# A change to a kernel

A Trainium2 kernel in raw Bass. Each change is traced through the code before it is run; then its result is given, and at the end why.

## The inputs

From the reference program:

~~~python
kernel_name = 'mk_recurrent_d1_jaxref_r8_1e2448'
~~~

The reference program's inputs, by name, type and shape:

~~~text
L0_attn_hidden_states: float32 [2, 512, 512]
L0_attn_in_proj_w: float32 [18560, 512]
L0_attn_conv_w: float32 [10240, 1, 4]
L0_attn_conv_b: float32 [10240]
L0_attn_dt_bias: float32 [128]
L0_attn_D: float32 [128]
L0_attn_norm_w: float32 [8192]
L0_attn_out_proj_w: float32 [512, 8192]
L0_ffn_w1: int32 [5504, 64]
L0_ffn_s1: float32 [11008]
L0_ffn_w2: int32 [5504, 64]
L0_ffn_s2: float32 [11008]
L0_ffn_w3: int32 [5504, 64]
L0_ffn_s3: float32 [11008]
~~~

## The kernel

This version passes the check below. Parts that the changes do not touch are left out, as marked.

~~~python
from contextlib import ExitStack
import concourse.bass as bass
from concourse import mybir
ALU = mybir.AluOpType
ACT = mybir.ActivationFunctionType
F32 = mybir.dt.float32
R32 = mybir.dt.float32r
I32 = mybir.dt.int32
P = 128
SEQS, SEQ, DIM = 2, 512, 512
KT = DIM // P
HEADS, HD = 128, 64
GROUPS, CHUNK = 8, 128
INTER = HEADS * HD
# ... lines 15 to 17 left out
NC = SEQ // CHUNK
TT = SEQS * SEQ // P
CONVS = GCH // P + 2
TILES = GCH // P
BODIES = SEQS * GROUPS
NQ = 4
Q_DT, Q_DEC, Q_CS, Q_CD = range(NQ)
# ... lines 25 to 36 left out
class Body:
    def __init__(self, n, seq, group):
        self.n, self.seq, self.group = n, seq, group
    def plus(self, d):
        m = self.seq + d
        if m == self.seq:
            return self
        return Body(self.n + d, m % SEQS, self.group + m // SEQS if m // SEQS else self.group)
    def exists(self):
        return not isinstance(self.n, int) or 0 <= self.n < BODIES
# ... lines 47 to 68 left out
def by_blocks(t):
    return paired(t) and t % 2 == 1 and t >= TILES - 1
def blocks_before(t):
    return sum(1 for u in range(t) if by_blocks(u))
def group_exists(group):
    return not isinstance(group, int) or 0 <= group < GROUPS
def gate_piece(body, k):
    if body.seq == 1 and k >= 2:
        group, pos = body.group + 1, k - 2
    elif body.seq == 0 and k < 2:
# ... lines 79 to 82 left out
def out_piece(body, k):
    return [(body.group, k)] if body.seq == 0 and body.exists() else []
def bc_piece(body, k):
    nx = body.plus(1)
    first = 3 if nx.seq else 2
# ... lines 88 to 94 left out
def by_head(ap):
    return ap.rearrange("p (c j d) -> p c j d", j=2, d=HD)
def per_token(hp, q, k, chunks):
    return (hp[:, q, k, :].rearrange("p (j c) -> p c j", j=2)[:, 0:chunks, :].unsqueeze(3)
            .broadcast_to((P, chunks, 2, HD)))
def build(nc, x, w_conv, w_gate, w_out, w_dt, conv_p, norm_p, head_p, consts, w1q, w1s, w3q, w3s,
# ... lines 101 to 108 left out
    with ExitStack() as ctx:
        def sem(name):
            return ctx.enter_context(nc.semaphore(name))
# ... lines 112 to 143 left out
        hp = [alloc(main, f"hp{h}", [NQ, TILES, 2 * NC]) for h in range(2)]
# ... lines 145 to 173 left out
        xdt = [alloc(main, "xdt0", [NC * P]), xdt1]
# ... lines 175 to 193 left out
        small_in = sem("small_in")
        wdt_in = sem("wdt_in")
        bn_done = sem("bn_done")
        lnr_done = sem("lnr_done")
        xn_done = sem("xn_done")
        xnt_done = sem("xnt_done")
        xnhi_done = sem("xnhi_done")
        xnlo_done = sem("xnlo_done")
        wdt_s = sem("wdt_s")
        wdtlo_s = sem("wdtlo_s")
        dtp_done = sem("dtp_done")
        pick_done = sem("pick_done")
        dmm_done = sem("dmm_done")
        dc_done = sem("dc_done")
        pa = sem("pa")
        pd = sem("pd")
        dt_done, wg_done = sem("dt_done"), sem("wg_done")
        qt_tr = sem("qt_tr")
        qt_ev = sem("qt_ev")
        cs_out = [sem(f"cs_out{b}") for b in range(SEQS)]
        e_out = [sem(f"e_out{b}") for b in range(SEQS)]
        hp0_ev = sem("hp0_ev")
        hp_out = sem("hp_out")
        init_p = sem("init_p")
        rawx_in = [sem(f"rawx_in{i}") for i in range(2)]
        rawb_in = sem("rawb_in")
        rawg_in = sem("rawg_in")
        gate0_in = [sem(f"gate0_in{i}") for i in range(4)]
        rawo_in = sem("rawo_in")
        hp_in = [sem(f"hp_in{i}") for i in range(2)]
        row_in = [sem(f"row_in{i}") for i in range(LM_BUFS)]
        ec_in = [sem(f"ec_in{i}") for i in range(2)]
        whi_x, whi_b, whi_g, whi_o = sem("whi_x"), sem("whi_b"), sem("whi_g"), sem("whi_o")
        ws_o = sem("ws_o")
        wlo_x, wlo_b, wlo_g, wlo_o = sem("wlo_x"), sem("wlo_b"), sem("wlo_g"), sem("wlo_o")
        xp_done, bp_done = sem("xp_done"), sem("bp_done")
        tap0_x, tap0_b = sem("tap0_x"), sem("tap0_b")
        taps_x, taps_b = sem("taps_x"), sem("taps_b")
        xs_done, bs_done = sem("xs_done"), sem("bs_done")
        gate_done = sem("gate_done")
        gev_done = sem("gev_done")
        gs_done = sem("gs_done")
        gm_mm, gm_done = sem("gm_mm"), sem("gm_done")
        bt_mm, bt_done = sem("bt_mm"), sem("bt_done")
# ... lines 238 to 243 stand in the diff
        yd_done, yo_done = sem("yd_done"), sem("yo_done")
        st_mm, st0_done, st1_done, st_done = sem("st_mm"), sem("st0_done"), sem("st1_done"), sem("st_done")
        y1_done, t0_done, add_done, yg_done = sem("y1_done"), sem("t0_done"), sem("add_done"), sem("yg_done")
        hi_done, lo_done, sq_done, sqa_done = sem("hi_done"), sem("lo_done"), sem("sq_done"), sem("sqa_done")
        o_done = sem("o_done")
        zero_done = sem("zero_done")
        acc_done = sem("acc_done")
        mamba_out = sem("mamba_out")
        q_in = [[sem(f"q_in{i}{k}") for k in range(Q_BUFS[i])] for i in range(3)]
        sh_in = sem("sh_in")
        nib_done = [sem(f"nib_done{i}") for i in range(3)]
        val_done = [sem(f"val_done{i}") for i in range(3)]
        fhi_done = [sem(f"fhi_done{i}") for i in range(3)]
        flo_done = [sem(f"flo_done{i}") for i in range(3)]
        up_done = sem("up_done")
        fs_done = sem("fs_done")
        fm_done = sem("fm_done")
        hhi_done = sem("hhi_done")
        hlo_done = sem("hlo_done")
        dn_done = sem("dn_done")
        g_done = sem("g_done")
        r1_done = sem("r1_done")
        r2_done = sem("r2_done")
        s_in = [sem(f"s_in{i}") for i in range(2)]
        o_out = [sem(f"o_out{i}") for i in range(2)]
        def sums(body):
            return ps_x if body.is_number(BODIES - 1) else ps_g
        half = [slice(NC * b, NC * (b + 1)) for b in range(SEQS)]
        def token_steps(eng, b):
            eng.wait_ge(pa, (N_SOFT + N_EXPS) * b + N_SOFT)
            eng.wait_ge(pd, N_PD * b + 1)
            eng.tensor_tensor(qt[Q_DT][:, half[b], :], qt[Q_DT][:, half[b], :], ecs[:, half[b], :],
                              ALU.add).then_inc(dt_done, 1)
            eng.wait_ge(dt_done, 3 * b + 1)
            eng.tensor_scalar(qt[Q_DT][:, half[b], :], qt[Q_DT][:, half[b], :], DT_MIN, DT_MAX, ALU.max,
                              ALU.min).then_inc(dt_done, 1)
            eng.wait_ge(dt_done, 3 * b + 2)
            eng.tensor_scalar(qt[Q_CD][:, half[b], :], qt[Q_DT][:, half[b], :], heads[:, 2:3], None,
                              ALU.mult).then_inc(dt_done, 1)
        block = ctx.enter_context(nc.Block())
        N_SOFT = 3
        N_EXPS = NC + 1
        N_PD = 1 + NC
        def gate_raw_tile(group, pos):
# ... lines 288 to 293 left out
        def bc_tile(body, i):
            return b_t[:, :] if i == 0 else c_t[:, body.seq, :]
        def bc_raw(body):
            if body.n == 0:
                return lm[3][:, 0:NC, :].rearrange("p c l -> p (c l)")
            return raw_g[:, :] if body.seq else raw_o[:, :]
# ... lines 300 to 303 left out
        def wait_hp(eng, body):
            if body.n == 0:
                eng.wait_ge(hp0_ev, NQ)
            else:
                eng.wait_ge(hp_in[body.seq], 16 * (body.group + body.seq))
# ... lines 309 to 313 left out
        def _(sp):
            for t in range(NC):
                sp.dma_start(x_in[:, t, :], x_t[t]).then_inc(x_in_s[t], 16)
            def load_hp(body):
                wait(sp, st_done, TILES * (body.n - 1))
                sp.dma_start(hp[body.seq][:, :, :, :], hp_d[body.seq, :, :, body.group]).then_inc(hp_in[body.seq], 16)
            def load_rows(body, k):
                bd, kr = at(body, k, 3)
                if bd.exists():
# ... lines 323 to 328 left out
                    sp.dma_start(lm[m % LM_BUFS][:, :, :].rearrange("p (j c) l -> p j (c l)", j=2),
                                 cs_d[bd.seq, GH * bd.group + 2 * kr:GH * bd.group + 2 * kr + 2, :]
                                 .partition_broadcast(P)).then_inc(row_in[m % LM_BUFS], 16)
            def blocks_out(t):
                if by_blocks(t):
                    sp.wait_ge(blk_done, blocks_before(t) + 1)
                    wait(sp, xtok_in, 16 * BLK * blocks_before(t))
                    sp.dma_start(xb_d.rearrange("g i c b j -> (g i) (c b j)"), z[:, 1, :]).then_inc(xb_out, 16)
            def tokens_in(t):
                if by_blocks(t):
                    sp.wait_ge(xb_out, 16 * (blocks_before(t) + 1))
                    sp.wait_ge(yd_done, t - 1)
                    for b in range(BLK):
                        sp.dma_start(xdt[1][32 * b:32 * b + 32, :].rearrange("i (c g j) -> i c g j", c=NC, g=BLK),
                                     xb_d[:, :, :, b].rearrange("g i c j -> i c g j")).then_inc(xtok_in, 16)
            def step(body, k):
# ... lines 345 to 356 left out
                if bd.exists():
# ... lines 358 to 360 left out
                    for j in range(2):
                        sp.dma_start(ec[ke % 2][HD * j:HD * j + HD, :],
                                     e_d[bd.seq, GH * bd.group + 2 * ke + j, CHUNK:SEQ].partition_broadcast(HD)
# ... lines 364 to 378 left out
                for nb, i in bc_piece(body, k + 1):
                    wait(sp, wlo_b, 2 * nb.n + i)
                    if nb.seq:
# ... lines 382 to 445 left out
                load_up(m, k, rows)
                load_down(m - 1, P)
            over_tiles(sp, load_q, 2)
            load_down(MT, MREST)
            for t in range(TT):
                if t == 0:
                    sp.wait_ge(hlo_done, 2 * (MT + 1))
                    sp.wait_ge(mamba_out, 16 * SEQS)
                wait(sp, r2_done, t - 1)
                wait(sp, o_out[t % 2], 16 * (t // 2))
                sp.dma_start(fa[:, t % 2, :], mamba_d[t]).then_inc(s_in[t % 2], 16)
                sp.dma_start(q_s[t % 2][0][:, :], x_t[t]).then_inc(s_in[t % 2], 16)
                if t:
                    store_out(sp, t - 1)
            store_out(sp, TT - 1)
            for k in range(2):
                sp.wait_ge(o_out[k], 16 * (TT // 2 + k))
        @block.tensor
        def _(pe):
            def fp32_chunks(dst, lhs, rhs, chunks):
                for c in chunks:
                    mm = pe.matmul(dst[:, c * P:(c + 1) * P], lhs(c), rhs(c), start=True, stop=True)
                return mm
            def project_bc(bd, i):
                pe.wait_ge(wlo_b, 2 * bd.n + i + 1)
                t = slice(bd.seq * SEQ, (bd.seq + 1) * SEQ)
                split_mm(pe, ps_g[:, :], [
                    (conv_hi[2][:, q, :], conv_lo[2][:, q, :], xn_hi[:, q, t], xn_lo[:, q, t])
                    for q in range(KT)]).then_inc(bp_done, 1)
            def y_off(body, k):
                n = TILES * body.n + k
                pv, kp = at(body, k, -1)
                if pv.exists():
                    pe.wait_ge(st_done, n)
                    pe.wait_ge(y1_done, n - 1 if paired(n) and k % 2 else n)
                    fp32_chunks(ps_y, lambda c: state[:, c - 1, :], lambda c: c_t[:, pv.seq, c * P:(c + 1) * P],
                                range(1, NC)).then_inc(yo_done, 1)
            def conv(body, k):
                bd, kx = at(body, k, 3)
                if bd.exists():
                    m = TILES * bd.n + kx
                    pe.wait_ge(wlo_x, m + 1)
                    wait(pe, taps_x, 3 * m)
                    t = slice(bd.seq * SEQ, (bd.seq + 1) * SEQ)
                    split_mm(pe, ps_a[:, :], [
# ... lines 491 to 497 stand in the diff
                        mm = pe.matmul(dst[HD * j:HD * j + HD, c * P:(c + 1) * P],
                                       xdt[n % 2][:, c * P + HD * j:c * P + HD * j + HD],
                                       lm[n % LM_BUFS][:, NC * j + c, :], start=True, stop=True)
                mm.then_inc(yd_done, 1)
            def two_diags(body, k):
                n = TILES * body.n + k
                pe.wait_ge(t0_done, n)
                diag(n - 1, ps_y)
                if by_blocks(n):
                    pe.wait_ge(st_done, n)
                else:
                    pe.wait_ge(xw_done, n + 1)
                diag(n, ps_x)
            def y_diag(body, k):
                n = TILES * body.n + k
                if body.exists():
                    if n == 0:
                        pe.wait_ge(pa, N_SOFT + N_EXPS + 1)
                        pe.wait_ge(pd, N_PD + 1)
                    wait(pe, t0_done, n)
                    diag(n, ps_y)
                    state_mm(body, k)
            def state_mm(body, k):
                n = TILES * body.n + k
                if body.exists():
                    pe.wait_ge(xw_done, n + 1)
                    if paired(n) and k % 2:
                        pe.wait_ge(y1_done, n + 1)
                    if k == 0:
                        pe.wait_ge(bt_done, body.n + 1)
                    fp32_chunks(ps_x, lambda c: b_tok[:, c, :], lambda c: xw[:, c * P:(c + 1) * P], range(NC - 1)
                                ).then_inc(st_mm, 1)
            def gate_mm(body, k):
                nx = body.plus(1)
                bd, kg = at(body, k, 2)
                if bd.exists():
                    m = TILES * bd.n + kg
                    pe.wait_ge(wlo_g, 8 * bd.group + 4 * (kg // 4) + 4)
                    wait(pe, gev_done, m)
                    if k == 0:
                        pe.wait_ge(bt_done, body.n + 1)
                    if k == 1 and body.exists():
                        wait(pe, rs_done, body.n)
                    if k in (4, 5) and nx.exists():
# ... lines 542 to 544 left out
                    t = slice(bd.seq * SEQ, (bd.seq + 1) * SEQ)
                    o = slice(kg % 4 * P, kg % 4 * P + P)
# ... lines 547 to 549 left out
            def out_mm(body, k):
                n = TILES * body.n + k
                po, ko = at(body, k, -2)
                if po.exists():
# ... lines 554 to 557 left out
                    for c in range(NC):
                        if ko == 0:
                            wait(pe, acc_done, NC * (po.n - 1) + c + 1)
                        o = slice(c * P, (c + 1) * P)
# ... lines 562 to 567 left out
            def extra(body, k):
# ... lines 569 to 574 left out
                if k == 6 and nx.exists():
# ... lines 576 to 578 left out
                    fp32_chunks(ps_g, lambda c: b_t[:, c * P:(c + 1) * P],
                                lambda c: c_t[:, nx.seq, c * P:(c + 1) * P], range(NC)).then_inc(gm_mm, 1)
# ... lines 581 to 586 left out
            def sum_squares(body, k):
                before = body.plus(-1)
                if k == 0 and before.exists():
# ... lines 590 to 603 left out
                    else:
                        pe.wait_ge(sqa_done, (TILES - 1) * BODIES - 1)
                        pe.wait_ge(sq_done, TILES * BODIES)
                        for c in range(NC):
                            o = slice(c * P, (c + 1) * P)
# ... lines 609 to 611 left out
            def turn_x(body, k):
                n = TILES * body.n + k
                bd, k1 = at(body, k, 1)
                if bd.exists() and not by_blocks(n + 1):
# ... lines 616 to 669 left out
            def steps_dt(b, dst):
                t = slice(b * SEQ, (b + 1) * SEQ)
# ... lines 672 to 702 left out
            for j in range(2):
                mm = pe.matmul(ps_x[:, HD * j:HD * j + HD], d_row[:, :], pick[:, j, :], start=True, stop=True)
# ... lines 705 to 724 left out
            def up(m, k, rows, b, i, last=1):
                t = slice(b * SEQ, (b + 1) * SEQ)
# ... lines 727 to 743 left out
            for t in range(TT):
# ... lines 745 to 748 left out
                for h in col_parts(t):
                    dst = bank[4 + t % 4] if h.start == 0 else bank[0]
                    for m, r in enumerate(rows):
# ... lines 752 to 754 left out
                        o = slice(t * P, (t + 1) * P)
# ... lines 756 to 760 left out
        def _(act):
            def round_x(body, k):
                bd, kx = at(body, k, 4)
                if bd.exists():
# ... lines 765 to 767 left out
                    act.activation(conv_hi[kx % 2][:, :, :], raw_x[:, kx % 2, :].rearrange("p (k j) -> p k j", k=KT),
                                   ACT.Copy).then_inc(whi_x, 1)
            def raw_bc(body, k):
                nx = body.plus(1)
                if k in (4, 5) and nx.exists():
# ... lines 773 to 778 left out
                    pos = BC_POS[i]
                    act.activation(bc_tile(nx, i), ps_g[:, :], ACT.Identity, scale=cw_all[:, nx.group, pos, 3:4],
                                   bias=cw_all[:, nx.group, pos, 4:5]).then_inc(tap0_b, 1)
            def round_bc(body, k):
                for bd, i in bc_piece(body, k):
                    act.wait_ge(rawb_in, 16 * (2 * bd.n + i + 1))
                    wait(act, bp_done, 2 * bd.n + i)
                    act.activation(conv_hi[2][:, :, :], bc_raw(bd).rearrange("p (k j) -> p k j", k=KT),
                                   ACT.Copy).then_inc(whi_b, 1)
            def round_gate(body, k):
                for group, pos in gate_piece(body, k):
                    wait_gate_piece(act, group, pos)
                    wait(act, gate_done, 2 * TILES * (group - 1) + TILES + (4 if pos < 4 else 8))
                    act.activation(gate_hi[pos // 4][:, pos % 4, :], raw_g[:, :], ACT.Copy).then_inc(whi_g, 1)
            def round_out(body, k):
                for group, pos in out_piece(body, k):
                    act.wait_ge(rawo_in, 16 * (TILES * group + pos + 1))
                    if body.is_number(0) and pos == 0:
                        act.wait_ge(xnt_done, TT)
                    if body.is_number(0) and pos == 4:
                        for b in range(SEQS):
                            act.wait_ge(cs_out[b], 16)
                            act.wait_ge(e_out[b], 16)
                        act.wait_ge(qt_tr, NQ * SEQS)
                    wait(act, o_done, 2 * TILES * (group - 1) + TILES + pos + 1)
                    if body.is_number(0) and pos == 0:
                        act.wait_ge(small_in, 16 * 4)
                    act.activation(raw_o[:, :], raw_o[:, :], ACT.Copy, scale=nw_all[:, group, pos:pos + 1]
                                   ).then_inc(ws_o, 1)
                    act.wait_ge(ws_o, TILES * group + pos + 1)
                    act.activation(wout_hi[pos // 4][:, pos % 4, :], raw_o[:, :], ACT.Copy).then_inc(whi_o, 1)
            def weights(body, k):
                round_x(body, k)
                raw_bc(body, k)
                round_bc(body, k)
                round_gate(body, k)
                round_out(body, k)
            def work_a(body, k):
                bd, k1 = at(body, k, 1)
                if bd.exists():
                    m = TILES * bd.n + k1
                    if k1 == 0:
                        wait_hp(act, bd)
                    act.wait_ge(min_done, m + 1)
                    for u in range(2 * NC):
# ... lines 824 to 829 stand in the diff
                act.activation(gate[:, kg % 4, :], gate[:, kg % 4, :], ACT.Silu).then_inc(gs_done, 1)
            def silu_x(bd, kx):
                m = TILES * bd.n + kx
                act.wait_ge(taps_x, 3 * m + 3)
                wait(act, y1_done, m - 3)
                act.activation(xt[:, kx % 4, :], z[:, kx % 2, :], ACT.Silu).then_inc(xs_done, 1)
            def gate_raw(body, k):
                bd, kg = at(body, k, 2)
                if bd.exists():
                    m = TILES * bd.n + kg
                    act.wait_ge(gate_done, m + 1)
                    wait(act, yg_done, m - 3)
                    if (m - 4) % TILES:
                        wait(act, sqa_done, (TILES - 1) * ((m - 4) // TILES) + (m - 4) % TILES)
                    act.activation(gate[:, kg % 4, :], gate_bank(body, k)[:, :], ACT.Copy).then_inc(gev_done, 1)
            def silu_bc(nx, i):
                act.wait_ge(taps_b, 3 * (2 * nx.n + i) + 3)
                act.activation(bc_tile(nx, i), bc_tile(nx, i), ACT.Silu).then_inc(bs_done, 1)
            def raw_x_conv(body, k):
                bd, kx = at(body, k, 3)
                if bd.exists():
                    m = TILES * bd.n + kx
                    pos = X_POS[kx]
                    act.wait_ge(xp_done, m + 1)
                    wait(act, xs_done, m - 1)
                    if by_blocks(m - 2):
                        act.wait_ge(xb_out, 16 * (blocks_before(m - 2) + 1))
                    act.activation(z[:, kx % 2, :], ps_a[:, :], ACT.Identity, scale=cw_all[:, bd.group, pos, 3:4],
                                   bias=cw_all[:, bd.group, pos, 4:5]).then_inc(tap0_x, 1)
            def silus(body, k):
                nx = body.plus(1)
                for d in range(2):
                    bd, kg = at(body, k, d)
                    if bd.exists():
                        silu_gate(bd, kg)
                bd, kx = at(body, k, 2)
                if bd.exists():
                    silu_x(bd, kx)
                if k in (4, 6) and nx.exists():
                    silu_bc(nx, k // 2 - 2)
            def late_silu(body, k):
                bd, kx = at(body, k, 3)
                if bd.exists():
                    silu_x(bd, kx)
            def work_b(body, k):
                raw_x_conv(body, k)
                rest(body, k)
            def rest(body, k):
                n = TILES * body.n + k
                if k % 2 == 0:
                    silus(body, k)
                pv, kp = at(body, k, -1)
                gate_first = paired(n) and k % 2
                if gate_first:
                    gate_raw(body, k)
                if pv.exists():
                    act.wait_ge(yg_done, n)
                    wait(act, o_done, n - 2)
                    act.activation(y_hi[:, kp % 2, :], yt[:, kp % 2, :], ACT.Copy).then_inc(hi_done, 1)
                    if kp == 0:
                        wait(act, ss_mm, pv.n)
                        wait(act, sqa_done, (TILES - 1) * pv.n)
                    if pv.is_number(0) and kp == 0:
                        act.wait_ge(pa, 2 * N_SOFT + N_EXPS)
                    act.activation(sq_tile(kp), yt[:, kp % 2, :], ACT.Square, scale=GCH ** -0.5).then_inc(sq_done, 1)
                if not gate_first:
                    gate_raw(body, k)
                if k % 2 == 0:
                    late_silu(body, k)
            def step(body, k):
                work_a(body, k)
                weights(body, k)
                work_b(body, k)
            def round_xn(b):
                for t in range(NC * b, NC * b + NC):
                    act.wait_ge(xnt_done, t + 1)
                    act.activation(xn_hi[:, :, t * P:(t + 1) * P],
                                   bank[4 + t % 4][:, :].rearrange("p (k j) -> p k j", k=KT), ACT.Copy
                                   ).then_inc(xnhi_done, 1)
            def softplus(b, src):
                soft_exp(b, src)
                soft_ln(b)
            def soft_exp(b, src):
                n_pa = (N_SOFT + N_EXPS) * b
                if b == 0:
                    act.wait_ge(small_in, 16 * 4)
                act.wait_ge(dtp_done, b + 1)
                act.activation(qt[Q_DEC][:, half[b], :].rearrange("p c l -> p (c l)"), src[:, :],
                               ACT.Abs, bias=heads[:, 0:1]).then_inc(pa, 1)
                act.wait_ge(pa, n_pa + 1)
                act.activation(soft[:, half[b], :], qt[Q_DEC][:, half[b], :], ACT.Exp, scale=-1.0).then_inc(pa, 1)
            def soft_ln(b):
                act.wait_ge(pa, (N_SOFT + N_EXPS) * b + 2)
                act.activation(ecs[:, half[b], :], soft[:, half[b], :], ACT.Ln, bias=1.0).then_inc(pa, 1)
            def send_sums(b):
                act.wait_ge(pd, N_PD * (b + 1))
                act.dma_start(cs_d[b].rearrange("h (c l) -> h c l", c=NC), qt[Q_CS][:, half[b], :]).then_inc(cs_out[b], 16)
            def decays(b):
                act.activation(ecs[:, half[b], :], qt[Q_CS][:, half[b], :], ACT.Exp).then_inc(pa, 1)
                for c in range(NC * b, NC * b + NC):
                    act.activation(qt[Q_DEC][:, c, :], qt[Q_CS][:, c, :], ACT.Exp, bias=qt[Q_CS][:, c, CHUNK - 1:CHUNK],
                                   scale=-1.0).then_inc(pa, 1)
                act.wait_ge(pa, (N_SOFT + N_EXPS) * b + N_SOFT + 1)
                act.dma_start(e_d[b].rearrange("h (c l) -> h c l", c=NC), ecs[:, half[b], :]).then_inc(e_out[b], 16)
            def stage_hp(b):
                if b:
                    act.wait_ge(hp_out, 16 * b)
                for q in (Q_CS, Q_CD):
                    act.wait_ge(qt_tr, NQ * b + q + 1)
                    act.activation(stage[:, q, :, :, :].rearrange("p g k (j c) -> p c (g k) j", c=NC),
                                   qt_bank[q][:, :].rearrange("p (c u j) -> p c u j", c=NC, j=2),
                                   ACT.Copy, scale=-1.0 if q == Q_CS else 1.0).then_inc(qt_ev, 1)
            def first_hp():
                for q in range(NQ):
                    act.wait_ge(qt_tr, q + 1)
                    act.activation(hp[0][:, q, :, :].rearrange("p k (j c) -> p c k j", c=NC),
                                   qt_bank[q][:, :].rearrange("p (c g k j) -> p g c k j", c=NC, g=GROUPS, j=2)[:, 0],
                                   ACT.Copy, scale=-1.0 if q == Q_CS else 1.0).then_inc(hp0_ev, 1)
            act.dma_start(ident[:, :], consts[0]).then_inc(ident_in, 16)
# ... lines 949 to 954 left out
            act.activation(wdt_hi[:, :, :], wdt_raw[:, :, :], ACT.Copy).then_inc(wdt_s, 1)
# ... lines 956 to 968 left out
            for j in range(2):
                o = slice(HD * j, HD * j + HD)
                act.activation(dc_all[o, :, :], ps_x[o, o].rearrange("p (g k) -> p g k", g=GROUPS), ACT.Copy
                               ).then_inc(dc_done, 1)
            raw_bc(FILL, 5)
            silu_bc(Body(0, 0, 0), 0)
            raw_x_conv(FILL, 6)
            first_hp()
            silu_bc(Body(0, 0, 0), 1)
            silu_x(Body(0, 0, 0), 0)
            silu_x(Body(0, 0, 0), 1)
            gate_raw(FILL, 6)
            round_x(FILL, 7)
            work_a(FILL, 7)
            raw_x_conv(FILL, 7)
            gate_raw(FILL, 7)
            stage_hp(0)
            soft_exp(1, ps_y)
            def send_hp(k):
                for b in range(SEQS):
                    if k == 2 * b + 1:
                        act.wait_ge(qt_ev, NQ * (b + 1))
                        act.dma_start(hp_d[b], stage[:, :, :, :, :]).then_inc(hp_out, 16)
            def first_steps(body, k):
                if k in (1, 2):
                    raw_x_conv(body, k)
                    round_x(body, k)
                if k == 2:
                    send_sums(1)
                    decays(1)
                if k == 3:
                    stage_hp(1)
                else:
                    work_a(body, k)
                if k in (0, 3):
                    raw_x_conv(body, k)
                    round_x(body, k)
                if k == 0:
                    soft_ln(1)
                if k == 3:
                    work_a(body, k)
                round_bc(body, k)
                round_gate(body, k)
                round_out(body, k)
                rest(body, k)
                send_hp(k)
            def step(body, k):
                if body.n == 0 and k < 4:
# ... lines 1017 to 1022 stand in the diff
                for i in parts:
                    act.wait_ge(val_done[i], m + 1)
                    if i < 2:
                        wait(act, up_done, 2 * m - 2)
                        act.activation(up_hi[i][k][:, :, 0:rows],
                                       up_cols(q_s[i][k % Q_BUFS[i]], rows),
                                       ACT.Copy).then_inc(fhi_done[i], 1)
                    else:
                        act.activation(w2_hi[0:rows, m, :], q_s[i][0][0:rows, :], ACT.Copy).then_inc(fhi_done[i], 1)
            def ahead(s):
                if s == 5:
                    act.wait_ge(bs_done, 2 * BODIES)
                    act.wait_ge(wlo_g, 8 * GROUPS)
                    act.wait_ge(wlo_o, TILES * GROUPS)
                if s in (5, 6):
                    unpack(0, 0, 0, P, UP[s - 5:s - 4])
            def drain(k):
                if k == 1:
                    unpack(1, 1, 0, P, UP)
            over_bodies(act, step, ahead, drain=drain)
            act.wait_ge(acc_done, NC * BODIES)
            unpack(0, 0, 0, P, DOWN)
            def silus_up(m, k, rows):
                for b in range(SEQS):
                    act.wait_ge(up_done, 2 * m + b + 1)
                    wait(act, fm_done, 2 * m + b - 1)
                    act.activation(fa[0:rows, b, :], bank[4 * k + 2 * b][0:rows, :], ACT.Silu).then_inc(fs_done, 1)
            def hidden(m, k, rows):
                for b in range(SEQS):
                    act.wait_ge(fm_done, 2 * m + b + 1)
                    act.activation(h_hi[0:rows, m, b * SEQ:(b + 1) * SEQ], fh[0:rows, b, :],
                                   ACT.Copy).then_inc(hhi_done, 1)
            staggered(act, unpack, hidden, silus_up)
            for t in range(TT):
                for i, h in enumerate(col_parts(t)):
                    act.wait_ge(dn_done, t + i + 1)
                    if t == 0:
                        act.wait_ge(hlo_done, 2 * (MT + 1))
                    wait(act, o_out[t % 2], 16 * (t // 2))
                    src = bank[4 + t % 4] if i == 0 else bank[0]
                    act.activation(fh[:, t % 2, h], src[:, h], ACT.Silu).then_inc(g_done, 1)
            act.wait_ge(r2_done, TT + 1)
            act.dma_start(out_t[TT - 1][:, DIM // 2:DIM], fh[:, (TT - 1) % 2, DIM // 2:DIM]).then_inc(o_out[(TT - 1) % 2], 16)
        @block.vector
        def _(dve):
            def taps(bd, pos, dst, src, ready, done, i):
                dve.wait_ge(ready, i + 1)
                for d in range(1, 4):
                    if d > 1:
                        dve.wait_ge(done, 3 * i + d - 1)
                    dve.scalar_tensor_tensor(dst[:, d:SEQ], src[:, 0:SEQ - d], cw_all[:, bd.group, pos, 3 - d:4 - d],
                                             dst[:, d:SEQ], ALU.mult, ALU.add).then_inc(done, 1)
            def mask_gm(body, k):
                n = TILES * body.n + k
                nx = body.plus(1)
                if k == 7 and nx.exists():
                    dve.wait_ge(gm_mm, nx.n + 1)
                    wait(dve, sc_done, n + 1)
                    dve.tensor_tensor(gm[:, :, :], ps_g[:, :].rearrange("p (c l) -> p c l", c=NC),
                                      mask[:, :].unsqueeze(1).broadcast_to((P, NC, CHUNK)), ALU.mult
                                      ).then_inc(gm_done, 1)
            def smallest(body, k):
                bd, kr = at(body, k, 2)
                if bd.exists():
                    m = TILES * bd.n + kr
                    if kr == 0:
                        wait_hp(dve, bd)
                    dve.wait_ge(row_in[m % LM_BUFS], 16 * (m // LM_BUFS + 1))
                    dve.scalar_tensor_tensor(lm[m % LM_BUFS][:, :, :],
                                             hp[bd.seq][:, Q_CS, kr, :].unsqueeze(2).broadcast_to((P, 2 * NC, CHUNK)),
                                             -1.0, lm[m % LM_BUFS][:, :, :], ALU.mult, ALU.min).then_inc(min_done, 1)
            def scores(body, k):
                bd, k1 = at(body, k, 1)
                if bd.exists():
                    m = TILES * bd.n + k1
                    dve.wait_ge(exp_done, m + 1)
                    if k1 == 0:
                        dve.wait_ge(gm_done, bd.n + 1)
                    lm_c = lm[m % LM_BUFS][:, :, :].rearrange("p (j c) l -> p j (c l)", j=2)
                    dve.scalar_tensor_tensor(lm_c, lm_c, 1.0, gm[:, :, :].rearrange("p c l -> p (c l)").unsqueeze(1)
                                             .broadcast_to((P, 2, SEQ)), ALU.mult, ALU.mult).then_inc(sc_done, 1)
            def step(body, k):
                n = TILES * body.n + k
                nx = body.plus(1)
                pv, kp = at(body, k, -1)
                before = body.plus(-1)
                def sums_by_token():
                    dve.wait_ge(ss_mm, before.n + 1)
                    wait(dve, rv_done, before.n)
                    if body.exists():
                        dve.tensor_reduce(tok_sum[:, :], sums(before)[:, :].rearrange("p (c j) -> p c j", c=NC),
                                          mybir.AxisListType.X, ALU.add).then_inc(red_done, 1)
                        dve.wait_ge(red_done, before.n + 1)
                    dve.tensor_scalar(rstd_sum[:, :], tok_sum[:, :] if body.exists() else sums(before)[:, 0:NC], EPS,
                                      None, ALU.add).then_inc(rs_done, 1)
                def decayed():
                    dve.wait_ge(yo_done, n)
                    dve.wait_ge(ec_in[kp % 2], 32 * (TILES // 2 * pv.n + kp // 2 + 1))
                    dve.tensor_tensor(ec[kp % 2][:, :], ps_y[:, P:NC * P], ec[kp % 2][:, :], ALU.mult
# ... lines 1122 to 1138 stand in the diff
                            wait_hp(dve, body)
                        wait(dve, yd_done, n - 1)
                        dve.tensor_tensor(by_head(xdt[n % 2][:, :]), by_head(ps_x[:, :]),
                                          per_token(hp[body.seq], Q_DT, k, NC), ALU.mult).then_inc(xdt_done, 1)
# ... lines 1143 to 1149 stand in the diff
                    dve.transpose(z[:, 1, :], xt[:, (k + 2) % 4, :]).then_inc(blk_done, 1)
                if k == 1 and before.exists() and body.exists():
                    sums_by_token()
                if k == 0 and body.exists():
                    dve.wait_ge(bt_mm, body.n + 1)
                    wait(dve, st_mm, n)
                    dve.tensor_copy(b_tok[:, :, :], ps_g[:, :].rearrange("p (c n) -> p c n", c=NC)
                                    ).then_inc(bt_done, 1)
                mask_gm(body, k)
                if k in (4, 5) and nx.exists():
                    taps(nx, BC_POS[k - 4], bc_tile(nx, k - 4), ps_g, tap0_b, taps_b, 2 * nx.n + k - 4)
                if k == 2 and before.exists():
                    dve.wait_ge(rv_done, before.n + 1)
                    dve.wait_ge(o_done, TILES * (before.n + 1))
                    dve.wait_ge(zero_done, 1)
                    wait(dve, acc_done, NC * before.n)
                    for c in range(NC):
                        t = NC * before.seq + c
                        dve.scalar_tensor_tensor(acc[:, t, :], ps_o[c][:, :], rstd[:, c:c + 1], acc[:, t, :],
                                                 ALU.mult, ALU.add).then_inc(acc_done, 1)
                if n == 1:
                    token_steps(dve, 1)
                elif n == 2:
                    smallest(body, 1)
                elif n == 3:
                    stage_hp(1)
                    smallest(body, 2)
                    smallest(body, 3)
                else:
                    smallest(body, k)
                crowded = (k == 2 and before.exists()) or (k in (4, 5) and nx.exists()) or n in (1, 2, 3)
                crowded = crowded or by_blocks(n)
                if not crowded:
                    scores(body, k)
                def inner(ky, src):
                    m = TILES * body.n + ky
                    dve.wait_ge(yd_done, m + 1)
                    wait(dve, lo_done, m - 1)
                    wait(dve, sq_done, m - 1)
                    dve.scalar_tensor_tensor(yt[:, ky % 2, :], xt[:, ky % 4, :], dc_all[:, body.group, ky:ky + 1],
                                             src[:, :], ALU.mult, ALU.add).then_inc(y1_done, 1)
                def taps_x_conv():
                    bd, kx = at(body, k, 3)
                    if bd.exists():
                        taps(bd, X_POS[kx], z[:, kx % 2, :], ps_a, tap0_x, taps_x, TILES * bd.n + kx)
# ... lines 1195 to 1200 left out
                if body.exists():
# ... lines 1202 to 1204 left out
                    for c in range(1, NC - 1):
                        dve.wait_ge((st0_done, st1_done)[c - 1], n + 1 if c == 1 else 2 * n + 2)
                        for j in range(2):
                            o = slice(HD * j, HD * j + HD)
                            ins = dve.scalar_tensor_tensor(
                                state[:, c, o], state[:, c - 1, o], hp[body.seq][:, Q_CD, k, NC * j + c:NC * j + c + 1],
                                ps_x[:, c * P + HD * j:c * P + HD * j + HD], ALU.mult, ALU.add)
# ... lines 1212 to 1229 left out
            def norm(g):
                dve.wait_ge(lnr_done, 2 * g + 2)
                for t in range(*LN_TILES[g]):
                    dve.tensor_scalar(x_in[:, t, :], x_in[:, t, :], mv[:, t, 0:1], ln_r[:, t:t + 1], ALU.subtract,
                                      ALU.mult).then_inc(xn_done, 1)
            def low_xn(b):
                for t in range(NC * b, NC * b + NC):
                    dve.wait_ge(xnhi_done, t + 1)
                    o = slice(t * P, (t + 1) * P)
                    dve.tensor_tensor(xn_lo[:, :, o], bank[4 + t % 4][:, :].rearrange("p (k j) -> p k j", k=KT),
                                      xn_hi[:, :, o].bitcast(F32), ALU.subtract).then_inc(xnlo_done, 1)
            def relu_dt(b, src):
                dve.wait_ge(pa, (N_SOFT + N_EXPS) * b + 1)
                dve.tensor_scalar(qt[Q_DT][:, half[b], :].rearrange("p c l -> p (c l)"), src[:, :],
                                  heads[:, 0:1], 0.0, ALU.add, ALU.max).then_inc(pd, 1)
            def cumulate(b):
                dve.wait_ge(dt_done, 3 * (b + 1))
                for c in range(NC * b, NC * b + NC):
                    dve.tensor_tensor_scan(qt[Q_CS][:, c, :], ones[:, :], qt[Q_CD][:, c, :], 0.0, ALU.mult,
                                           ALU.add).then_inc(pd, 1)
            def stage_hp(b):
                if b:
                    dve.wait_ge(hp_out, 16 * b)
                for q in (Q_DT, Q_DEC):
# ... lines 1254 to 1295 left out
            def unpack(m, k, h, rows, parts):
                for i in parts:
                    if isinstance(m, int) and m == 0:
                        dve.wait_ge(sh_in, 16)
                    if i < 2:
# ... lines 1301 to 1306 left out
                        dve.scalar_tensor_tensor(sc, q, 1.0, sc, ALU.mult, ALU.mult).then_inc(val_done[i], 1)
                    else:
# ... lines 1309 to 1314 left out
                        dve.scalar_tensor_tensor(q_s[i][0][0:rows, :], q_raw[i][0][0:rows, :], 1.0,
                                                 q_s[i][0][0:rows, :], ALU.mult, ALU.mult).then_inc(val_done[i], 1)
# ... lines 1317 to 1324 left out
            def hidden(m, k, rows):
                for b in range(SEQS):
                    dve.wait_ge(fs_done, 2 * m + b + 1)
                    wait(dve, hlo_done, 2 * m + b - 1)
                    dve.tensor_tensor(fh[0:rows, b, :], bank[4 * k + 2 * b + 1][0:rows, :], fa[0:rows, b, :],
                                      ALU.mult).then_inc(fm_done, 1)
            staggered(dve, unpack, hidden)
            for t in range(TT):
                for i, h in enumerate(col_parts(t)):
                    dve.wait_ge(g_done, t + i + 1)
                    dve.wait_ge(s_in[t % 2], 32 * (t // 2 + 1))
                    dve.tensor_tensor(fh[:, t % 2, h], fh[:, t % 2, h], fa[:, t % 2, h], ALU.mult).then_inc(r1_done, 1)
                    dve.wait_ge(r1_done, t + i + 1)
                    dve.scalar_tensor_tensor(fh[:, t % 2, h], fh[:, t % 2, h], 1.0, q_s[t % 2][0][:, h], ALU.mult,
                                             ALU.add).then_inc(r2_done, 1)
        @block.gpsimd
        def _(pool):
            pool.memset(neg_half[:, :], -0.5).then_inc(init_p, 1)
            pool.memset(one[:, :], 1.0).then_inc(init_p, 1)
            def deviation(g):
                t = slice(*LN_TILES[g])
# ... lines 1346 to 1351 left out
            def weigh(b):
                pool.wait_ge(pa, (N_SOFT + N_EXPS) * (b + 1))
                pool.wait_ge(pd, N_PD * (b + 1))
                pool.tensor_tensor(qt[Q_DEC][:, half[b], :], qt[Q_DEC][:, half[b], :], qt[Q_DT][:, half[b], :],
                                   ALU.mult).then_inc(wg_done, 1)
# ... lines 1357 to 1379 left out
            def step(body, k):
                n = TILES * body.n + k
                pv, kp = at(body, k, -1)
# ... lines 1383 to 1388 left out
                def gated():
# ... lines 1390 to 1395 left out
                    pool.tensor_tensor(yt[:, kp % 2, :], yt[:, kp % 2, :], gate[:, kp % 4, :], ALU.mult
                                       ).then_inc(yg_done, 1)
                def sum_sq():
                    pool.wait_ge(sq_done, n)
                    wait(pool, sqa_done, (TILES - 1) * pv.n + kp - 1)
                    pool.tensor_tensor(sq_sum[:, :], sq_sum[:, :], sq_tile(kp), ALU.add).then_inc(sqa_done, 1)
                if pv.exists() and not chain_late:
# ... lines 1403 to 1430 left out
                if low_first and pv.exists():
                    low_y(body, k)
                if pv.exists() and kp > 0 and body.exists() and not (paired(n) and k == 0):
                    sum_sq()
                if pv.exists() and not low_first:
# ... lines 1436 to 1475 left out
            def hidden(m, k, rows):
                for b in range(SEQS):
                    t = slice(b * SEQ, (b + 1) * SEQ)
# ... lines 1479 to 1491 left out
def col_parts(t):
    return [slice(0, DIM // 2), slice(DIM // 2, DIM)] if t == TT - 1 else [slice(0, DIM)]
# ... lines 1494 to 1564 left out
~~~

## The check

Each version is built for the chip and then run in the instruction-level simulator with its race detector on. The run must end, and the outputs must be finite and agree with the reference within bounds. A version can fail by a data race, a semaphore race, a deadlock, NaN or inf, wrong values, a read of memory that it has not written, or a refusal by the build. The simulator fills memory that was never written with NaN and refuses most reads of bytes that still belong to an earlier tile.

## Change 1, to the kernel above

~~~diff
--- before.py
+++ after.py
@@ -238,6 +238,7 @@
         ss_mm, rs_done, rv_done = sem("ss_mm"), sem("rs_done"), sem("rv_done")
         red_done = sem("red_done")
         tx_done = sem("tx_done")
+        xdt_act = sem("xdt_act")
         blk_done, xb_out, xtok_in = sem("blk_done"), sem("xb_out"), sem("xtok_in")
         xdt_done, xw_done = sem("xdt_done"), sem("xw_done")
         min_done, exp_done, sc_done = sem("min_done"), sem("exp_done"), sem("sc_done")
@@ -491,7 +492,10 @@
                         (conv_hi[kx % 2][:, q, :], conv_lo[kx % 2][:, q, :], xn_hi[:, q, t], xn_lo[:, q, t])
                         for q in range(KT)]).then_inc(xp_done, 1)
             def diag(n, dst):
-                pe.wait_ge(xdt_done, n + 1)
+                if by_blocks(n):
+                    pe.wait_ge(xdt_act, blocks_before(n) + 1)
+                else:
+                    pe.wait_ge(xdt_done, n + 1 - blocks_before(n))
                 pe.wait_ge(sc_done, n + 1)
                 for c in range(NC):
                     for j in range(2):
@@ -824,6 +828,16 @@
                         e = act.activation(lm[m % LM_BUFS][:, u, :], lm[m % LM_BUFS][:, u, :], ACT.Exp,
                                            bias=hp[bd.seq][:, Q_CS, k1, u:u + 1])
                     e.then_inc(exp_done, 1)
+            def weigh_x(body, k):
+                n = TILES * body.n + k
+                if by_blocks(n):
+                    act.wait_ge(xw_done, n + 1)
+                    for c in range(NC):
+                        for j in range(2):
+                            o = slice(c * P + HD * j, c * P + HD * j + HD)
+                            e = act.activation(xdt[1][:, o], xdt[1][:, o], ACT.Copy,
+                                               scale=hp[body.seq][:, Q_DT, k, NC * j + c:NC * j + c + 1])
+                    e.then_inc(xdt_act, 1)
             def silu_gate(bd, kg):
                 m = TILES * bd.n + kg
                 act.wait_ge(gev_done, m + 1)
@@ -1017,6 +1031,7 @@
                     first_steps(body, k)
                 else:
                     work_a(body, k)
+                    weigh_x(body, k)
                     weights(body, k)
                     work_b(body, k)
             def unpack(m, k, h, rows, parts):
@@ -1122,17 +1137,12 @@
                                       ).then_inc(t0_done, 1)
                 if k == 1 and before.exists() and not body.exists():
                     sums_by_token()
-                if by_blocks(n):
-                    decayed()
                 if body.exists():
                     if by_blocks(n):
                         dve.wait_ge(xtok_in, 16 * BLK * (blocks_before(n) + 1))
                         dve.wait_ge(st_mm, n)
                         dve.tensor_tensor(by_head(xw[:, :]), by_head(xdt[1][:, 0:(NC - 1) * P]),
                                           per_token(hp[body.seq], Q_DEC, k, NC - 1), ALU.mult).then_inc(xw_done, 1)
-                        dve.wait_ge(xw_done, n + 1)
-                        dve.tensor_tensor(by_head(xdt[1][:, :]), by_head(xdt[1][:, :]),
-                                          per_token(hp[body.seq], Q_DT, k, NC), ALU.mult).then_inc(xdt_done, 1)
                     else:
                         dve.wait_ge(tx_done, n + 1 - blocks_before(n))
                         if k == 0:
@@ -1143,7 +1153,7 @@
                         wait(dve, st_mm, n)
                         dve.tensor_tensor(by_head(xw[:, :]), by_head(ps_x[:, 0:(NC - 1) * P]),
                                           per_token(hp[body.seq], Q_DEC, k, NC - 1), ALU.mult).then_inc(xw_done, 1)
-                if pv.exists() and not by_blocks(n):
+                if pv.exists():
                     decayed()
                 if by_blocks(n + 2):
                     dve.wait_ge(xs_done, n + 3)
~~~

### Trace

1. The diff, hunk by hunk.
 - A semaphore `xdt_act` is added.
 - `diag(n, dst)` on PE waits for `xdt_act` on block tiles, and otherwise for `xdt_done` at `n + 1 - blocks_before(n)`.
 - ACT gains `weigh_x`: 8 in-place Copy activations on `xdt[1]`, scaled by `hp[body.seq][:, Q_DT, k, ...]`, the last one incrementing `xdt_act`.
 - ACT's `step` calls `weigh_x` between `work_a` and `weights`.
 - DVE loses the early `decayed()` on block tiles, and also the `xw_done` self-wait and the `Q_DT` product that incremented `xdt_done`.
 - DVE's later `decayed()` now runs for every `pv.exists()`.

2. Which tiles are blocks? `by_blocks` requires `paired(t)`, odd `t` and `t >= TILES - 1`. Each group holds (8·128)/128 = 8 tiles, so `TILES` is 8. Candidates are 7, 9, 11 and so on, subject to the omitted `paired`. `first_steps` handles only `n` 0 to 3, so skipping `weigh_x` there loses no block tile.

3. Do the counts match? Suppose 7 and 9 are blocks. Before tile 7, `xdt_done` has 7 increments, from tiles 0 to 6. Tile 7 waits `xdt_act >= 1`. Tile 8 raises `xdt_done` to 8, and `diag(8)` waits 8 + 1 - 1 = 8. Tile 9 waits `xdt_act >= 2`. In general, non-block tiles through a non-block n number n + 1 - blocks_before(n), and block n is the (blocks_before(n) + 1)th. Both hold through n = 127. Only ACT increments `xdt_act` and only DVE increments `xdt_done`, so each threshold names one producer. No other printed line waits on `xdt_done`; parts of `turn_x` and Pool's step are left out.

4. Is the arithmetic the same? `by_head` is `(c j d)`, so head j of chunk c starts at c·128 + 64·j, which is the new `o`. `per_token` views `hp` as `(j c)`, so its scalar index is NC·j + c, also what `weigh_x` uses. First slice: 0:64 with column 0. Middle slice, c=2, j=0: 256:320 with column 2. Last slice, c=3, j=1: 448:512 with column 7. The eight slices cover all 512 elements once. ACT computes `func(scale * in + bias)`, and a [P,1] scale with Copy is the form `round_out` uses with `nw_all`. All operands are in SBUF, so no PSUM bank gains an accessor.

5. Can ACT overwrite `xdt[1]` before the DMA lands or while DVE reads it? DVE does `dve.wait_ge(xtok_in, 16 * BLK * (blocks_before(n) + 1))` before its `xw` product, and that product increments `xw_done`. ACT does `act.wait_ge(xw_done, n + 1)`. The chain from DMA to DVE to ACT covers the fourth chunk too, although `xw` reads only three, because the DMA wait covers all transfers. PE's earlier reads from `diag(n-2)` ended before the DMA, by `sp.wait_ge(yd_done, t - 1)`. Closed by those three waits.

6. Does one increment on the eighth activation cover the other seven? The Trainium skill describes ScalarE as a strict FIFO engine, and an engine-attached increment fires on completion. `work_a` signals its 8 exponentials through `e.then_inc(exp_done, 1)` likewise. The eight slices are disjoint, so no activation consumes another's result.

7. Can a later write hit `xdt[1]` while it is still used? The next token DMA, for t = n + 2, waits `yd_done` at n + 1, which includes `diag(n)`; `diag(n)` waits for `xdt_act`. An odd non-block tile on DVE has `wait(dve, yd_done, n - 1)` before its write, giving the same cover. This closes.

8. Can `hp[seq]` be reloaded while ACT reads `Q_DT`? `load_hp` waits `st_done` at `TILES * (body.n - 1)`, meaning that every tile of the previous user, body n - 2, has completed its state. For block tile n, `state_mm` waits `y1_done` at n + 1, since `paired(n) and k % 2`; `inner` waits `yd_done` at m + 1, and that needs `xdt_act`. ACT's reads therefore precede the final `st_done`. The initial visibility of `hp` comes from `wait_hp(act, bd)` in `work_a` at k1 == 0, one step earlier.

9. Does the new ACT wait close a cycle with DVE? At step 9 ACT finishes `work_a` for tile 10, needing `min_done` 11; DVE's `smallest` in step 8 produces that. ACT then waits `xw_done` 10. DVE's `xw` at step 9 needs `st_mm` 9, from PE's tile 8, and `xtok_in`. The latter needs the transpose at DVE step 7, which waits `xs_done` 10; `late_silu` in ACT step 6 gives tile 9. None of these needs ACT's step 9 work. DVE's step 8 taps for tile 11 need ACT's `raw_x_conv` at step 8, also earlier. SP's placement of `tokens_in` among its loads is left out, so its queue order cannot be fully traced.

10. Does moving `decayed()` after `xw` close one? `decayed` waits `yo_done` 9; `y_off` needs `st_done` 9 and `y1_done` 8, neither of which is held by `xw`. PE's `two_diags` then waits `t0_done` 9, which follows `decayed`, while `xw` asks only `st_mm` 9 and `xtok_in`; `yd_done` 8 for the latter means diagonals 0 to 7, finished in the previous pair. DVE passes `xw`, then `decayed`; ACT passes `weigh_x`; PE then runs both diagonals. `ps_y` still stays unwritten until `t0_done`.

11. `weigh_x` has no `body.exists()` test. Could a drain step such as n = 129 enter it? The old DVE line `if by_blocks(n): decayed()` also had none, and for n = 129 it would wait on a `yo_done` that `y_off` never makes, since `pv` does not exist there. The kernel that ends therefore has no traced block tile there. `pv.exists()` is likewise true for every real block tile, so the merged `decayed()` condition runs it exactly once.

12. Semaphore space: the printed and nearby declarations come to roughly 140, far below 256. No buffer is added.

13. Weighed together, the counts, slices and reuse orders close. The riskiest new access is ACT's in-place write of `xdt[1]`, closed by `act.wait_ge(xw_done, n + 1)` before it and `pe.wait_ge(xdt_act, blocks_before(n) + 1)` after it. The remaining doubt is the unseen SP order and any unseen `xdt_done` wait. The forecast is a pass.

Verdict before the run: it passes the check (chance of passing: 83 in 100).

### Result

The version passed the check. It also gave the right result on a Trainium2 chip.

## Why change 1 passed

A near version deadlocked:

~~~text
DeadlockException: Deadlock detected!
simulate(): machine quiescent with 5 timeline(s) still parked — deadlock:
  The program has branches, so an instruction said to be still to come may never run.
  Core 0: PE is stuck at I-2739 (EventSemaphore, just before kernel.py:502): xdt_act (Sem182) is 0 and must be >= 1. Nothing found on this core adds to it.
  Core 0: PL is stuck at I-21679 (EventSemaphore, just before kernel.py:1388): hi_done (Sem201) is 6 and must be >= 7. ACT I-12423 (Activation, kernel.py:902) would add 1, but comes 3 instructions after I-12419, where ACT is stuck; 121 more instructions would add to it.
[cut]
~~~

From that version to this one:

~~~diff
--- before.py
+++ after.py
@@ -913,5 +913,4 @@
             def step(body, k):
                 work_a(body, k)
-                weigh_x(body, k)
                 weights(body, k)
                 work_b(body, k)
@@ -1033,4 +1032,5 @@
                 else:
                     work_a(body, k)
+                    weigh_x(body, k)
                     weights(body, k)
                     work_b(body, k)
~~~

ACT's part of the kernel defines `step(body, k)` twice. The later one, which begins `if body.n == 0 and k < 4:` and calls `first_steps`, replaces the earlier, and it is the one that `over_bodies(act, step, ahead, drain=drain)` receives. Python's name binding, visible in the code, decides the case: only a call in the later body emits instructions. Here `weigh_x(body, k)` stands there, after `work_a`.

The near version had the call in the earlier, dead `step`, so no increment of `xdt_act` existed. Its message says so: PE waits for `xdt_act` to be at least 1, the value is 0, and "Nothing found on this core adds to it". One is the threshold of the first block tile, `blocks_before(n) + 1` with no block before it. Pool's wait on `hi_done` (6, needing 7) likely follows from that stall.

With the call live, each block tile's eighth activation raises `xdt_act`. `act.wait_ge(xw_done, n + 1)` puts the in-place scaling after DVE's read of the unscaled `xdt[1]`, and the `xdt_act` wait in `diag` puts PE's read after the scaling. Data and counts thus stay ordered.

The trace in hindsight. The forecast was right. Steps 3 and 5 decided it: counts of `xdt_act` and `xdt_done`, and the order DMA, DVE, ACT, PE. The trace did not see that ACT's `step` is defined twice.

Step 8's "one step earlier" is false: a block tile has odd k, so the `k1 == 0` wait runs 2 to 8 steps earlier.

Step 12's "far below 256" is likely false: the message gives `hi_done` Sem201, and at least 36 declarations follow it, so ids likely reach 237 or more; its count of about 140 declarations stands.

Step 9 left SP's order open and step 13 unseen `xdt_done` waits; the passing run settles that neither blocks this version. Steps 2 and 3 rest on the left-out `paired`.

To carry over. When a change adds a call that makes the only increment of a new semaphore, check that the call stands in the function definition that is live where the engine's loop receives it, and not in an earlier one of the same name.
